# A change to a kernel

A Trainium2 kernel in raw Bass. Each change is traced through the code before it is run; then its result is given, and at the end why.

## The inputs

The reference program's inputs, by name, type and shape:

~~~text
L0_attn_x: float32 [2, 1024, 128]
L0_attn_miu_x: float32 [1, 1, 128]
L0_attn_lambda_: float32 [5, 1, 1, 128]
L0_attn_A_lora: float32 [128, 160]
L0_attn_B_lora: float32 [5, 32, 128]
L0_attn_td_miu: float32 [1, 1, 128]
L0_attn_td_A: float32 [128, 64]
L0_attn_td_B: float32 [64, 128]
L0_attn_u: float32 [2, 64]
L0_attn_Wr: float32 [128, 128]
L0_attn_Wk: float32 [128, 128]
L0_attn_Wv: float32 [128, 128]
L0_attn_Wg: float32 [128, 128]
L0_attn_Wo: float32 [128, 128]
L0_attn_gn_gamma: float32 [128]
L0_attn_gn_beta: float32 [128]
L0_ffn_router_w: float32 [128, 16]
L0_ffn_w1: float32 [16, 128, 256]
L0_ffn_b1: float32 [16, 256]
L0_ffn_w2: float32 [16, 256, 128]
L0_ffn_b2: float32 [16, 128]
L0_c: float32 [2, 128]
L0_wmod: float32 [128, 768]
L1_attn_Wq: float32 [128, 512]
L1_attn_Wk: float32 [128, 512]
L1_attn_Wv: float32 [128, 512]
L1_attn_Wo: float32 [512, 128]
L1_ffn_gate_w: float32 [8, 128]
L1_ffn_w1: float32 [8, 128, 704]
L1_ffn_w2: float32 [8, 704, 128]
L1_ffn_w3: float32 [8, 128, 704]
L1_c: float32 [2, 128]
L1_wmod: float32 [128, 768]
~~~

## The kernel

This version passes the check below. Parts that the changes do not touch are left out, as marked.

~~~python
from contextlib import ExitStack
import numpy as np
import concourse.bass as bass
from concourse import mybir
F32 = mybir.dt.float32
I32 = mybir.dt.int32
U32 = mybir.dt.uint32
ALU = mybir.AluOpType
ACT = mybir.ActivationFunctionType
AX = mybir.AxisListType
P = 128
BATCH, SEQ, C = 2, 1024, 128
CHUNKS = SEQ // P
TILES = BATCH * CHUNKS
LN_EPS = 1e-5
RW_HEADS, RW_DIM = 2, 64
LORA = 32
MIXES = 5
TD_RANK = 64
LEAF = 32
GN_EPS = 1e-5 * RW_HEADS
LEVELS = 7
# ... lines 23 to 29 stand in the diff
PAY0 = C
HL_HEADS, HL_DIM = 16, 32
GROUPS = HL_HEADS * HL_DIM // P
HPG = P // HL_DIM
GAMMA = 0.99
# ... lines 35 to 48 left out
PAY = C + 4
MAIN1 = FULL1 * P
EXPERT1 = 2 * F1 + (FULL1 + 1) * C
def shape_constants():
    i = np.arange(P)
    row, col = i[:, None], i[None, :]
    parts = {}
    parts["ident"] = (row == col)
    parts["before"] = (row < col)
    parts["ones"] = np.ones((P, P))
    parts["head2"] = (row // RW_DIM == col // RW_DIM)
    parts["causal"] = np.concatenate([row <= col, row < col, row <= col], axis=1)
    parts["decay_row"] = np.broadcast_to(GAMMA ** (col + 1.0), (P, P))
    parts["decay_out"] = GAMMA ** (row + 1.0)
    parts["decay_inv"] = GAMMA ** -(row + 1.0)
    s, t = row % LEAF, np.arange(LEAF)[None, :]
    leaf = [(s // 2 == t // 2) & (s <= t)]
    for m in (2, 4, 8, 16):
        leaf.append((s // (2 * m) == t // (2 * m)) & (s % (2 * m) < m) & (t % (2 * m) >= m))
    parts["leaf"] = np.concatenate(leaf, axis=1)
# ... lines 69 to 75 stand in the diff
    parts["base4"] = (row == 0) * CAP1 * np.arange(E1_LIVE)[None, :]
    parts["spare1"] = 2 * BATCH * SEQ + row + P * np.arange(2)[None, :]
    at, cols = {}, 0
    for name, a in parts.items():
        at[name] = (cols, cols + a.shape[1])
        cols += a.shape[1]
    return at, np.concatenate([np.asarray(a, np.float32) for a in parts.values()], axis=1)
CONST_AT, _ = shape_constants()
CONST_COLS = max(b for _, b in CONST_AT.values())
def bass_adaln_stack(nc, t, out):
    ctx = ExitStack()
    with ctx:
        def sb(name, shape, dt=F32):
            return ctx.enter_context(nc.sbuf_tensor(name, shape, dt))
        def sem(name):
            return ctx.enter_context(nc.semaphore(name))
        const = sb("const", [P, CONST_COLS])
        def cst(name):
            a, b = CONST_AT[name]
            return const[:, a:b]
        x_sb = sb("x_sb", [P, TILES, C])
# ... lines 97 to 102 left out
        bank = [quad[:, i, :] for i in range(4)]
        bank.append(None)
        pair = ctx.enter_context(nc.psum_tensor("pair", [P, 1024], F32))
        bank[4] = ctx.enter_context(nc.psum_tensor("bank6", [P, 512], F32))
        bank.append(ctx.enter_context(nc.psum_tensor("bank7", [P, 512], F32)))
        W1 = {n: sb(f"hla_w{n}", [P, HL_HEADS * HL_DIM]) for n in "qkv"}
        W1["o"] = sb("hla_wo", [P, GROUPS, C])
        s_w1 = sem("s_w1")
        blank = sb("blank", [P, 2, PAY])
        s_fill = sem("s_fill1")
# ... lines 113 to 118 stand in the diff
        rstd0 = sb("rstd0", [P, TILES])
        h_pay = sb("h_pay", [P, TILES, PAY0])
        h_all = h_pay[:, :, 0:C]
        router = sb("router", [P, E0])
# ... lines 123 to 126 left out
        yt = sb("e_yt", [P, TILES, C])
        weight = sb("router_weight", [P, TILES])
        slot0 = sb("slot_of_token", [P, TILES], U32)
        s_back = [sem(f"s_back{c}") for c in range(CHUNKS)]
        mx0 = sb("r_mx", [P, TILES, 8])
        oh0 = sb("r_oh", [P, TILES, E0])
        idf0 = sb("r_idf", [P, TILES])
        place0 = sb("r_place", [P, TILES])
        s_sent0, s_wall = sem("r_s_sent"), sem("s_wall")
        W0T = {n: sb(n, shape) for n, (shape, _) in rwkv_parameters(t).items()}
        halves = [pair[:, 0:512], pair[:, 512:1024]]
        wall = sb("wall", [P, E0, W0])
        with nc.cleanup_on_exit():
            rwkv_phase(nc, t, const, x_sb, x_bc, eps_pow, mod_col, mod_row, bank, pair, cst, W0T, mv0, rstd0, W1, s_w1,
                       s_w2, sbw, h_all, blank, s_fill, router, s_router, gate, s_gate,
                       wall, s_wall, mx0, oh0, idf0, place0, slot0, s_sent0)
        with nc.sbuf_tensor("hT_all", [P, TILES, P], F32) as hT_all:
            with nc.cleanup_on_exit():
                expert_phase(nc, t, const, bank + halves, cst, wall, s_wall, oh0, idf0, place0, s_sent0, mx0, gate, gate_rows,
                             s_gate, yt, weight, slot0, s_back)
                layer1_phase(nc, t, const, x_sb, x_bc, eps_pow, sbw[:, 1], mod_col, mod_row, quad, bank, pair, cst,
                             hT_all, W1, s_w1, s_w2, s_fill, gate_rows, yt, weight, slot0, s_back, wall, h_all,
# ... lines 149 to 166 left out
def rwkv_phase(nc, t, const, x_sb, x_bc, eps_pow, mod_col, mod_row, bank, pair, cst, W0T, mv, rstd, W1, s_w1, s_w2,
               sbw_all, h_all, blank, s_fill, router, s_router, gate, s_gate1, wall, s_wall, mx, oh, idf, place,
               slot, s_sent):
    with ExitStack() as ctx:
        def sb(name, shape, dt=F32):
            return ctx.enter_context(nc.sbuf_tensor(name, shape, dt))
        def sem(name):
            return nc.alloc_semaphore(name)
# ... lines 175 to 185 left out
        s_rows, s_clamp, s_sbw, s_set = sem("s_rows"), sem("s_clamp"), sem("s_sbw"), sem("s_set")
# ... lines 187 to 281 left out
        s_slab = [sem(f"s_slab{g}") for g in range(len(SLABS))]
# ... lines 283 to 294 left out
        def _(sp):
# ... lines 296 to 326 left out
            sp.dma_start(staged[TAIL1:P, :, 2 * F1 + MAIN1:],
                         blank[TAIL1:P, 0:1, 0:C].to_broadcast([P - TAIL1, E1_LIVE, C])).then_inc(s_w2, 16)
            regions = t["moe0_slots"][0:E0 * REGION, :].rearrange("(e s k p) n -> s k p e n", e=E0, k=2, p=P)
            for g, slabs in enumerate(SLABS):
                for s in slabs:
                    for k in range(2):
                        sp.dma_start(regions[s, k], blank[:, 0:1, 0:C].to_broadcast([P, E0, C])).then_inc(s_slab[g], 16)
# ... lines 334 to 340 stand in the diff
        def start(eng, i):
            if not isinstance(i, int) or i:
                eng.wait_ge(s_state, i * 3)
            eng.wait_ge(s_gT, i + 1)
        def steps(eng, front, step, tail):
            front()
            step(0, 0, True, False)
            for j in range(0, CHUNKS // 2 - 1):
                step(j * 2 + 1, 1, True, True)
                step(j * 2 + 2, 0, True, True)
            step(CHUNKS - 1, 1, False, True)
            for part in tail:
                part(CHUNKS - 1, 1)
        @block.vector
        def _(dve):
# ... lines 356 to 373 left out
            def columns(layer):
                dve.wait_ge(s_cols, layer + 1)
                cols = bank[3][:, layer * 4:(layer + 1) * 4].rearrange("p (n b) -> p n b", n=2)
                for n in range(2):
                    dve.tensor_scalar(mod_col[:, layer, n, :], cols[:, n, :], float(n), None, ALU.add).then_inc(s_colv, 1)
            def gate_rows_of(layer):
                dve.wait_ge(s_rows, 2 * layer + 1)
# ... lines 381 to 392 left out
            def norm_rows_of(layer):
                dve.wait_ge(s_rows, 2 * layer + 2)
                srows = bank[4 + layer][:, :].rearrange("p (k b n) -> p k b n", k=2, b=BATCH)
                for k in range(2):
                    dve.tensor_scalar(sbw_all[:, layer, k], srows[:, k], float(k), None, ALU.add).then_inc(s_sbw, 1)
# ... lines 398 to 421 left out
            def front():
# ... lines 423 to 440 left out
            def statistics(n, q):
# ... lines 442 to 447 left out
            def normalise(n, q):
# ... lines 449 to 452 left out
            def output(n, q):
                dve.wait_ge(s_o, n + 1)
                dve.wait_ge(s_iter, n + 1)
                dve.scalar_tensor_tensor(out=gated[:, :, :], in0=bank[4][:, 0:N].rearrange("p (b n) -> p b n", b=BATCH),
                                         scalar=0.5, in1=mod_row[:, 0, 0], op0=ALU.mult, op1=ALU.mult)\
                    .then_inc(s_gated, 1)
            def moe_input(n, q):
                dve.wait_ge(s_iter, n + 2)
                for b in range(BATCH):
                    dve.bn_stats(nst[:, b, :], x_bc[:, b, bass.ds(n, 1), :]).then_inc(s_nst, 1)
# ... lines 463 to 495 left out
            def one_hot(k):
                tiles, at, count = span(k)
                dve.wait_ge(s_ridx, at.stop + k)
                dve.tensor_copy(idf[:, at], idx[:, at, 0]).then_inc(s_ridx, 1)
                dve.wait_ge(s_ridx, at.stop + k + 1)
                dve.tensor_tensor(oh[:, at, :], cst("iota16")[:, None, :].to_broadcast([P, count, E0]),
                                  idf[:, at, None].to_broadcast([P, count, E0]), ALU.is_equal).then_inc(s_roh, 1)
            def place_of(k):
# ... lines 504 to 506 left out
                dve.tensor_tensor(places[:, at, :], ranked, oh[:, at, :], ALU.mult).then_inc(s_place, 1)
                dve.wait_ge(s_place, k * 2 + 1)
                dve.tensor_reduce(place[:, at], places[:, at, :], AX.X, ALU.add).then_inc(s_place, 1)
            def step(i, q, prepare, tail):
# ... lines 511 to 521 left out
                for m in lv:
# ... lines 523 to 528 left out
                    dve.tensor_tensor(halves(rl[m + 1], m)[:, :, 1], halves(rl[m], m)[:, :, 1],
                                      tp[:, :, 0:1].to_broadcast([P, N >> (m + 1), 1 << m]), ALU.mult).then_inc(s_r, 1)
# ... lines 531 to 539 left out
                    if m == 4:
# ... lines 541 to 545 left out
                        if tail:
                            output(i - 1, 1 - q)
# ... lines 548 to 556 left out
                dve.tensor_tensor(prod[:, :, :], scores[:, :, 0:160],
                                  cst("leaf")[:, None, :].to_broadcast([P, 4, 160]), ALU.mult).then_inc(s_prod, 1)
                dve.wait_ge(s_prod, i + 1)
                dve.tensor_reduce(leafs[:, :, :], prod[:, :, :].rearrange("p u (l n) -> p u n l", n=LEAF), AX.X,
                                  ALU.add).then_inc(s_leaf, 1)
                dve.wait_ge(s_leaf, i + 1)
                for k in range(4):
                    rows = slice(k * LEAF, (k + 1) * LEAF)
                    dve.tensor_copy(att[rows, :, rows], leafs[rows, :, :]).then_inc(s_att, 1)
                if i == CHUNKS - 1:
                    place_of(1)
                if tail:
                    moe_input(i - 1, 1 - q)
# ... lines 570 to 572 left out
                dve.tensor_tensor(kv[:, :, :], bank[5][:, N:2 * N].rearrange("p (b n) -> p b n", b=BATCH),
                                  cst("head2")[:, None, :].to_broadcast([P, BATCH, P]), ALU.mult).then_inc(s_state, 1)
# ... lines 575 to 578 left out
            def last_but_one(n, q):
                chosen(2, range(12, 14))
                one_hot(2)
            def place_last_but_one(n, q):
                place_of(2)
            def route_last(n, q):
# ... lines 585 to 591 stand in the diff
            pool.sem_inc(s_iter, 1)
            def difference(n):
                pool.wait_ge(s_ht, n * 2 + 2)
                pool.wait_ge(s_xn, n * 3 + 1)
                pool.tensor_tensor(dxa[:, :, :], hT[:, :, 0:P], hT[:, :, 1:], ALU.subtract).then_inc(s_dxa, 1)
# ... lines 597 to 607 left out
            def front():
                pool.memset(eps_pow[:, :], -0.5).then_inc(s_set, 1)
                pool.memset(blank[:, :, :], 0.0).then_inc(s_set, 1)
# ... lines 611 to 615 left out
                pool.tensor_copy(blank[:, :, C], cst("spare1")).then_inc(s_set, 1)
# ... lines 617 to 628 left out
            def add(n, q):
                pool.wait_ge(s_gated, n + 1)
                pool.tensor_tensor(x_bc[:, :, bass.ds(n, 1), :], x_bc[:, :, bass.ds(n, 1), :],
# ... lines 632 to 638 left out
            place_cb = place[:, :].rearrange("p (c b) -> p c b", b=BATCH)
            def slots_of(k):
# ... lines 641 to 643 left out
                for g, slabs in enumerate(SLABS):
                    if a <= slabs[0] < b:
                        pool.wait_ge(s_slab[g], 16 * (2 * len(slabs) + (g == len(SLABS) - 1)))
                pool.wait_ge(s_slot, k + 1)
            def send(tiles):
                for n in tiles:
                    c = n % BATCH * CHUNKS + n // BATCH
                    pool.indirect_dma_start(out=t["moe0_slots"], out_offset=bass.IndirectOffsetOnAxis(
                        ap=slot[:, c:c + 1], axis=0), in_=h_all[:, c, :], in_offset=None).then_inc(s_sent, 16)
            def step(i, q, prepare, tail):
# ... lines 654 to 699 left out
        def _(act):
# ... lines 701 to 718 left out
            def lora_tanh(n):
                act.wait_ge(s_lora, n + 1)
                act.activation(lh[:, :], bank[1][:, 0:N], ACT.Tanh).then_inc(s_lh, 1)
                rows = slice(3 * LORA, 4 * LORA)
                act.activation(lh4[rows, :], bank[1][rows, N:2 * N], ACT.Tanh).then_inc(s_lh, 1)
# ... lines 724 to 742 left out
            def front():
# ... lines 744 to 762 left out
            def step(i, q, prepare, tail):
# ... lines 764 to 803 left out
        def _(pe):
# ... lines 805 to 811 left out
            def rows(layer, parts, out):
# ... lines 813 to 817 left out
                last.then_inc(s_rows, 1)
# ... lines 819 to 828 left out
            def mix(n):
# ... lines 830 to 832 left out
                for f in range(4):
                    rows = slice(f * LORA, (f + 1) * LORA)
                    pe.matmul(mixed(f), b_pad[rows, f, :], lh[rows, :], start=True, stop=True,
                              tile_position=(f * LORA, 0))
                rows = slice(3 * LORA, 4 * LORA)
# ... lines 838 to 857 left out
            def front():
# ... lines 859 to 877 left out
            def leaf_scores(slot, k_op, r_op):
                for u in range(4):
                    h, b = u // 2, u % 2
                    rows = slice(h * RW_DIM, (h + 1) * RW_DIM)
# ... lines 882 to 886 left out
            def transpose_heads(n, q):
                pe.wait_ge(s_yn, n * 4 + 4)
                for b in range(BATCH):
                    last = pe.transpose(bank[4][:, N + b * P:N + (b + 1) * P], yn[:, b, :], cst("ident"))
                last.then_inc(s_zt, 1)
            def keep_busy(count, of=4):
                for _ in range(count):
                    pe.matmul(bank[of][:, 0:N], cst("ident"), const[:, 0:N], start=True, stop=True)
            def output(n, q):
                pe.wait_ge(s_zg, n + 1)
                for b in range(BATCH):
                    last = pe.matmul(bank[4][:, b * P:(b + 1) * P], zT[:, b, :], wT[:, 4, :], start=True, stop=True)
                last.then_inc(s_o, 1)
# ... lines 900 to 904 left out
            def logits(n):
                pe.wait_ge(s_router, 16)
                pe.wait_ge(s_rht, n + 1)
                for b in range(BATCH):
                    last = pe.matmul(bank[2][:, 256 + b * E0:256 + (b + 1) * E0], hTr[:, b, :], router[:, :], start=True,
                                     stop=True)
                last.then_inc(s_rlog, 1)
            def ranks_before(k):
                a, b = BATCHES[k]
                out, first, count = bank[3 if k == 0 else 1], a * BATCH, (b - a) * BATCH
# ... lines 915 to 922 left out
            def ranks(k):
                a, b = BATCHES[k]
                out, first, count = bank[3 if k == 0 else 1], a * BATCH, (b - a) * BATCH
# ... lines 926 to 933 left out
            def step(i, q, prepare, tail):
# ... lines 935 to 976 left out
                for b in range(BATCH):
                    for k in (0, 2):
                        s0 = b * P + k * LEAF
                        for h in range(RW_HEADS):
                            rows, at = slice(h * RW_DIM, (h + 1) * RW_DIM), (h * BATCH + b) * 256
                            pe.matmul(pair[k * LEAF:(k + 1) * LEAF, at + 224:at + 256],
                                      kl[5][rows, s0:s0 + LEAF], rl[5][rows, s0 + LEAF:s0 + 2 * LEAF], start=True,
                                      stop=True, tile_position=(h * RW_DIM, k * LEAF))
                for b in range(BATCH):
                    for h in range(RW_HEADS):
                        rows, at = slice(h * RW_DIM, (h + 1) * RW_DIM), (h * BATCH + b) * 256
                        last = pe.matmul(pair[0:64, at + 160:at + 224], kl[6][rows, b * P:b * P + 64],
                                         rl[6][rows, b * P + 64:b * P + 128], start=True, stop=True,
# ... lines 990 to 1001 left out
                else:
                    ranks_before(1)
                    ranks(1)
                    keep_busy(2, 3)
# ... lines 1006 to 1017 left out
                pe.wait_ge(s_ktm, i + 1)
                for b in range(BATCH):
                    last = pe.matmul(bank[5][:, N + b * P:N + (b + 1) * P], ktm[:, b, :], v_sb[:, b, :], start=True,
                                     stop=True, skip_group_check=True)
# ... lines 1022 to 1038 stand in the diff
            steps(pe, front, step, (drain,))
# ... lines 1040 to 1046 stand in the diff
    with ExitStack() as ctx:
        def sb(name, shape, dt=F32):
            return ctx.enter_context(nc.sbuf_tensor(name, shape, dt))
        def sem(name):
# ... lines 1051 to 1068 stand in the diff
        limit = sb("r_limit", [P, TILES])
        wdyn = sb("e_w", [P, EXTRA0, W0])
# ... lines 1071 to 1084 stand in the diff
        block = ctx.enter_context(nc.Block())
        def tr(k):
            return bank[k][:, 2 * P:3 * P]
        def down(k):
            return bank[k][:, 3 * P:4 * P]
        def weights(n):
            return wall[:, n, :] if n < E0 else wdyn[:, n - E0, :]
        @block.sync
        def _(sp):
            firsts = t["moe0_slots"][0:E0 * REGION, :].rearrange("(e r) n -> r e n", e=E0)[0:P]
            def load_weights(d):
# ... lines 1096 to 1134 stand in the diff
        def _(act):
            act.wait_ge(s_grow, 1)
            act.activation(gate_rows[:, :, :], bank[6][:, 0:E1_LIVE * C].rearrange("p (e n) -> p e n", e=E1_LIVE),
                           ACT.Copy).then_inc(s_growc, 1)
            act.activation(weight[:, :], mx[:, :, 0], ACT.Exp, scale=-1.0).then_inc(s_exp, 1)
            for n in range(ALL):
                act.wait_ge(e_up, n + 1)
                for f in range(2):
                    act.activation(hid[n % DEPTH][:, f, :], bank[n % DEPTH][:, f * P:(f + 1) * P], ACT.Gelu,
# ... lines 1144 to 1149 stand in the diff
            dve.tensor_scalar(cnt_i[:, :], cnt_i[:, :], 7, None, ALU.logical_shift_right).then_inc(s_step, 1)
            dve.wait_ge(s_step, 2)
            dve.tensor_copy(extra[:, :], cnt_i[:, :]).then_inc(s_step, 1)
            dve.wait_ge(s_step, 3)
            dve.tensor_tensor(extra[:, :], extra[:, :], cst("first16"), ALU.subtract).then_inc(s_step, 1)
            dve.wait_ge(s_step, 4)
            dve.tensor_scalar(extra[:, :], extra[:, :], 0.0, None, ALU.max).then_inc(s_step, 1)
            dve.wait_ge(s_step, 5)
# ... lines 1158 to 1178 stand in the diff
            dve.wait_ge(s_exp, 2)
            dve.reciprocal(weight[:, :], weight[:, :]).then_inc(s_exp, 1)
            def inputs(n):
                dve.wait_ge(e_xt, n + 1)
# ... lines 1183 to 1191 stand in the diff
                    dve.scalar_tensor_tensor(out=begin[:, :], in0=begin[:, :], scalar=float(P), in1=cst("shift16"),
# ... lines 1193 to 1213 stand in the diff
                if n + 2 < ALL:
                    inputs(n + 2)
                if n >= 3:
                    results(n - 3)
                if 0 <= n - 8 <= 4:
                    move(n - 8)
# ... lines 1220 to 1234 stand in the diff
                    pe.wait_ge(s_x[[b > n for _, b in LOADS].index(True)], 16)
                else:
                    pe.wait_ge(s_xd[n - E0], 16)
                if n >= DEPTH:
                    pe.wait_ge(e_y, n - DEPTH + 1)
                if n == 6:
                    pe.wait_ge(s_growc, 1)
                if n == 7:
                    pe.wait_ge(s_step, 1)
                pe.transpose(tr(n % DEPTH), xg[:, n % E0, :], cst("ident")).then_inc(e_xt, 1)
            def up(n):
# ... lines 1246 to 1250 left out
                for f in range(2):
                    last = pe.matmul(bank[n % DEPTH][:, f * P:(f + 1) * P], weights(n)[:, f * P:(f + 1) * P],
                                     xgT[n % DEPTH][:, :], start=True, stop=True)
                last.then_inc(e_up, 1)
            def down_product(n):
                pe.wait_ge(e_gelu, 2 * n + 2)
                for f in range(2):
                    pe.matmul(down(n % DEPTH), hid[n % DEPTH][:, f, :], weights(n)[:, F0 + f * P:F0 + (f + 1) * P],
                              start=(f == 0), stop=False)
                pe.matmul(down(n % DEPTH), weights(n)[:, W0 - 1:W0].to_broadcast([P, P]), cst("ident"), start=False,
                          stop=True).then_inc(e_down, 1)
            for n in range(-2, ALL + 3):
                if n + 2 < ALL:
                    transpose(n + 2)
                if 0 <= n < ALL:
# ... lines 1266 to 1268 left out
            pe.wait_ge(e_y, ALL - 1)
            for _ in range(14):
                pe.matmul(bank[0][:, 0:2 * P], cst("ident"), const[:, 0:2 * P], start=True, stop=True)
def layer1_phase(nc, t, const, x_sb, x_bc, eps_pow, sbw, mod_col, mod_row, quad, bank, pair, cst, hT_all, W, s_w1, s_w2,
                 s_fill, gate_rows, yt, weight, slot0, s_back, wall, h_all, out):
    with ExitStack() as ctx:
        def sb(name, shape, dt=F32):
            return ctx.enter_context(nc.sbuf_tensor(name, shape, dt))
        def sem(name):
            return nc.alloc_semaphore(name)
# ... lines 1279 to 1302 left out
        E = E1_LIVE
# ... lines 1304 to 1312 left out
        idf = sb("g_idf", [P, BATCH, 2])
        oh = sb("g_oh", [P, BATCH, 2, E])
        ohs = sb("g_ohs", [P, BATCH, E])
        cum = sb("g_cum", [P, BATCH, E])
        place = sb("g_place", [P, BATCH, 2, E])
# ... lines 1318 to 1330 left out
        ends = sb("g_ends", [1, E])
        step_of = sb("g_step_of", [1, E])
        le = sb("g_le", [1, TABLE1, E])
        ln = sb("g_ln", [1, TABLE1, E])
        te = sb("g_te", [1, TABLE1])
# ... lines 1336 to 1365 left out
        s_cnt, s_tab, s_table = sem("g_s_cnt"), sem("g_s_tab"), sem("g_s_table")
        NT, NB = ALL1, 3
# ... lines 1368 to 1370 left out
        xg = [sb(f"f_xg{k}", [P, 2, PAY]) for k in range(NB)]
# ... lines 1372 to 1376 left out
        yg = [sb(f"f_y{k}", [P, 2, C]) for k in range(2)]
# ... lines 1378 to 1394 left out
        def live(i, k, d, last=UNITS):
# ... lines 1396 to 1400 left out
        def steps(eng, step):
            step(0, -2)
            step(0, -1)
            for i in range(2):
                for k in range(PER):
                    step(i, k)
            for n in range(0, CHUNKS - 3):
                for k in range(PER):
                    step(n + 2, k)
            for k in range(PER + 3):
                step(CHUNKS - 1, k)
# ... lines 1412 to 1443 left out
        def _(pe):
# ... lines 1445 to 1584 left out
            def step(i, k):
# ... lines 1586 to 1598 left out
                if (i, k) == COUNT:
                    pe.wait_ge(r_cum, ROUTED1 * 2)
                    pe.wait_ge(s_ac, UNITS + 1)
                    pe.matmul(left[:, 3 * P:3 * P + E], cst("ones"), cum[:, 0, :], start=True,
                              stop=True).then_inc(s_cnt, 1)
# ... lines 1604 to 1608 left out
            def turn(n):
# ... lines 1610 to 1614 left out
                for k in range(halves(n)):
                    rows = xg[n % NB][:, k, 0:C] if n < TILES1 else pays[(CHUNKS - 1) % 2][:, k, 0, 0:C]
# ... lines 1617 to 1633 left out
            def down(n):
                w = wt[n % NB]
                pe.wait_ge(f_hid, block_of(n + 1, 0))
                if n == 0:
                    pe.wait_ge(f_blank, 2)
                for k in range(halves(n)):
                    if n:
                        pe.wait_ge(f_y, before(n - 1) + min(k + 1, halves(n - 1)))
                    cols = slice(k * P, (k + 1) * P)
                    for f in range(FULL1):
                        pe.matmul(acc[k], hid[n % 2][:, f, cols], w[:, 2 * F1 + f * C:2 * F1 + (f + 1) * C],
                                  start=(f == 0), stop=False)
                    pe.matmul(acc[k], hid[n % 2][:, FULL1, cols], w[:, 2 * F1 + MAIN1:], start=False,
                              stop=True).then_inc(f_down, 1)
# ... lines 1648 to 1664 left out
        def _(act):
# ... lines 1666 to 1672 left out
            def step(i, k):
# ... lines 1674 to 1742 left out
        def _(dve):
# ... lines 1744 to 1775 left out
            def stats(m):
                dve.wait_ge(s_x, m * BATCH + 2 * BATCH)
                for b in range(BATCH):
                    dve.bn_stats(nst[:, b, :], x_bc[:, b, bass.ds(m, 1), :]).then_inc(r_st, 1)
# ... lines 1780 to 1783 left out
            def normalise(m):
# ... lines 1785 to 1796 left out
            def logits(m):
                dve.wait_ge(r_gl, m * 2 + 2)
                for b in range(BATCH):
                    dve.tensor_reduce(lg[:, b, 0:E], gprod[:, b, :, :], AX.X, ALU.add).then_inc(r_lg, 1)
            def top2(m, count=True):
# ... lines 1802 to 1811 left out
                dve.tensor_copy(idf[:, :, :], idx[:, :, 0:2]).then_inc(r_idf, 1)
                dve.wait_ge(r_idf, m + 1)
                dve.tensor_tensor(oh[:, :, :, :],
                                  cst("iota16")[:, None, None, 0:E].to_broadcast([P, BATCH, 2, E]),
                                  idf[:, :, :, None].to_broadcast([P, BATCH, 2, E]), ALU.is_equal).then_inc(r_oh, 1)
# ... lines 1817 to 1819 left out
                dve.tensor_tensor(ohs[:, :, :], oh[:, :, 0, :], oh[:, :, 1, :], ALU.add).then_inc(r_ohs, 1)
                dve.wait_ge(r_ohs, m + 1)
                dve.tensor_tensor(cum[:, 1, :], cum[:, 0, :], ohs[:, 0, :], ALU.add).then_inc(r_cum, 1)
            def ranked(m):
# ... lines 1824 to 1827 left out
                dve.tensor_tensor(place[:, :, :, :], oh[:, :, :, :],
                                  right[:, 232:240].rearrange("p (b e) -> p b e", b=BATCH)[:, :, None, :]
                                  .to_broadcast([P, BATCH, 2, E]), ALU.mult).then_inc(r_place, 1)
# ... lines 1831 to 1847 left out
            def step(i, k):
# ... lines 1849 to 1884 left out
                if (i, k) == COUNT:
                    dve.wait_ge(s_cnt, 1)
                    dve.tensor_scalar(cnt_i[:, :], left[0:1, 3 * P:3 * P + E], float(P - 1), None, ALU.add)\
                        .then_inc(s_tab, 1)
            def early_table():
# ... lines 1890 to 1896 left out
                dve.tensor_scalar(full_base[:, :], full_e[:, :], float(CAP1), None, ALU.mult).then_inc(s_full, 1)
# ... lines 1898 to 1904 left out
            def table():
# ... lines 1906 to 1913 left out
                dve.tensor_copy(ends[:, :], cnt_i[:, :]).then_inc(s_tab, 1)
# ... lines 1915 to 1917 left out
                dve.scalar_tensor_tensor(out=nunit[:, :], in0=cst("iota16")[0:1, 0:E], scalar=-float(UNIT),
                                         in1=ends[:, :], op0=ALU.mult, op1=ALU.add).then_inc(s_tab, 1)
# ... lines 1920 to 1929 left out
                dve.tensor_tensor_scan(pair_ends[:, :], cst("ones")[0:1, 0:E], npair[:, :], 0.0, ALU.mult,
                                       ALU.add).then_inc(s_tab, 1)
                dve.wait_ge(s_tab, 10)
                dve.tensor_scalar(taken[:, 1:], pair_ends[:, :], float(WIDE1), None, ALU.min).then_inc(s_tab, 1)
# ... lines 1934 to 1941 left out
                dve.tensor_tensor_scan(ends[:, :], cst("ones")[0:1, 0:E], rest[:, :], 0.0, ALU.mult,
                                       ALU.add).then_inc(s_tab, 1)
                dve.wait_ge(s_tab, 15)
                for part, of, size in ((wide, pair_ends, WIDE1), (narrow, ends, NARROW1)):
                    dve.tensor_tensor(le[:, part, :], of[:, None, :].to_broadcast([1, size, E]),
                                      cst("iota_tile")[0:1, part, None].to_broadcast([1, size, E]),
                                      ALU.is_le).then_inc(s_tab, 1)
                dve.wait_ge(s_tab, 17)
                dve.tensor_reduce(te[:, :], le[:, :, :], AX.X, ALU.add).then_inc(s_tab, 1)
# ... lines 1951 to 1955 left out
                dve.tensor_reduce(bt[:, :], ln[:, :, :], AX.X, ALU.add).then_inc(s_tab, 1)
                dve.tensor_scalar(expert_of[:, :], te[:, :], float(E - 1), None, ALU.min).then_inc(s_tab, 1)
# ... lines 1958 to 1975 left out
                dve.tensor_scalar(row_of[:, wide], rt[:, wide], float(T1), None, ALU.mult).then_inc(s_tab, 1)
                dve.wait_ge(s_tab, 27)
                dve.tensor_scalar(row_of[:, narrow], rt[:, narrow], float(P), None, ALU.mult).then_inc(s_table, 1)
# ... lines 1979 to 2044 left out
        def _(pool):
# ... lines 2046 to 2052 left out
                pool.tensor_tensor(hT[b][:, None, :], hT_bc[:, b, bass.ds(i, 1), :], cst("ones")[:, None, :],
                                   ALU.mult).then_inc(s_hT, 1)
# ... lines 2055 to 2068 left out
            def products(m):
                for b in range(BATCH):
                    pool.wait_ge(r_h, m * BATCH + (b + 1))
                    pool.tensor_tensor(gprod[:, b, :, :], gate_rows[:, :, :],
                                       pays[m % 2][:, b, 0:1, 0:C].to_broadcast([P, E, C]), ALU.mult).then_inc(r_gl, 1)
            def payload(m):
# ... lines 2075 to 2078 left out
                pool.tensor_scalar(pay[:, :, :, C], pay[:, :, :, C], float(4 * P), None, ALU.add).then_inc(r_pay, 1)
# ... lines 2080 to 2092 left out
            for q in range(2):
                pool.tensor_scalar(pays[q][:, :, :, C], cst("pair").rearrange("p (b k) -> p b k", b=BATCH),
                                   float(2 * P * (q - 1)), None, ALU.add).then_inc(s_gset, 1)
# ... lines 2096 to 2143 left out
            def tokens(n):
# ... lines 2145 to 2147 left out
                pool.tensor_copy(token_of[n % 2][:, 0:halves(n)], xg[n % NB][:, 0:halves(n), C]).then_inc(f_tok, 1)
# ... lines 2149 to 2162 left out
            for b in range(BATCH):
# ... lines 2164 to 2168 left out
                pool.tensor_tensor(back[b][:, :, 0, :], back[b][:, :, 0, :],
                                   mod_row[:, 1, 1, b:b + 1, :].to_broadcast([P, ROUTED1, C]), ALU.mult).then_inc(f_sum, 1)
# ... lines 2171 to 2173 left out
        def _(sp):
# ... lines 2175 to 2187 left out
            def load(n):
                s = halves(n)
                rows, at = (full_row, n) if n < EARLY1 else (row_of, entry(n))
                row = sp.value_load(rows[0:1, at:at + 1], min_val=0, max_val=SLOTS1 - s * P)
# ... lines 2192 to 2215 left out
            rows = out.rearrange("b (c p) n -> b p c n", p=P)
            for b in range(BATCH):
                sp.wait_ge(f_sum, b * 3 + 3)
                sp.dma_start(rows[b][:, 0:ROUTED1, :], x_sb[:, b * CHUNKS:b * CHUNKS + ROUTED1, :]).then_inc(f_out, 16)
            for b in range(BATCH):
                sp.wait_ge(f_last, BATCH + b + 1)
                sp.dma_start(rows[b][:, ROUTED1, :], x_sb[:, b * CHUNKS + ROUTED1, :]).then_inc(f_out, 16)
# ... lines 2223 to 2266 left out
        t[name] = nc.dram_tensor(name, (SLOTS, C), F32, kind="Internal").ap()
# ... lines 2268 to 2271 left out
~~~

## The check

Each version is built for the chip and then run in the instruction-level simulator with its race detector on. The run must end, and the outputs must be finite and agree with the reference within bounds. A version can fail by a data race, a semaphore race, a deadlock, NaN or inf, wrong values, a read of memory that it has not written, or a refusal by the build. The simulator fills memory that was never written with NaN and refuses most reads of bytes that still belong to an earlier tile. The race detector takes semaphore waits and drains, with what follows from them, as order. Queue order serves between TensorE's matmuls and transposes, except in the row-tile case below; on another engine it does not order a compute instruction's write after an earlier compute instruction's read, whatever the distance. It also counts as data races, when nothing orders them, two engines on one PSUM bank and 32-partition quadrant, reads included; two matmuls from different row tiles of one tiling mode into one bank and quadrant; and two Pool instructions in which different Q7 cores both read or both write the same 16 partitions, the cores being counted from each operand's start partition. A wait on an engine's compute instruction covers its earlier compute instructions. Most reads of SBUF or PSUM bytes last written under another tensor's name are refused, padding included.

## Change 1, to the kernel above

~~~diff
--- before.py
+++ after.py
@@ -23,7 +23,7 @@
 E0, F0 = 16, 256
 EXTRA0 = (BATCH * SEQ - 1) // P
 REGION = BATCH * SEQ
-SLOTS = E0 * REGION + (2 * EXTRA0 + 1) * P
+SLOTS = E0 * REGION + (EXTRA0 + 1) * P
 BATCHES = ((0, 4), (4, 6), (6, 7), (7, 8))
 SLABS = ((0,), (1, 2), (3, 4), (5, 6, 7))
 W0 = 2 * F0 + 3
@@ -69,7 +69,8 @@
     parts["iota16"] = np.broadcast_to(np.arange(E0), (P, E0))
     parts["iota15"] = np.broadcast_to(np.arange(EXTRA0), (P, EXTRA0))
     parts["first16"] = np.broadcast_to(REGION // P * np.arange(E0) + 1, (P, E0))
-    parts["shift16"] = np.broadcast_to(E0 * REGION + EXTRA0 * P - REGION * np.arange(E0), (P, E0))
+    parts["shift16"] = np.broadcast_to(REGION - P - P * np.arange(E0), (P, E0))
+    parts["lane15"] = np.broadcast_to(row + P, (P, EXTRA0))
     parts["base16"] = (row == 0) * REGION * np.arange(E0)[None, :]
     parts["iota_tile"] = np.broadcast_to(np.concatenate([np.arange(WIDE1), np.arange(NARROW1)]), (P, TABLE1))
     parts["pair"] = 2 * (row + SEQ * np.repeat(np.arange(BATCH), 2) - P) + np.tile(np.arange(2), BATCH)
@@ -113,6 +114,7 @@
         t["moe1_slots"] = nc.dram_tensor("moe1_slots", (SLOTS1, PAY), F32, kind="Internal").ap()
         t["moe1_out"] = nc.dram_tensor("moe1_out", (2 * BATCH * SEQ + T1, C), F32, kind="Internal").ap()
         t["moe1_w"] = nc.dram_tensor("moe1_w", (E1_LIVE, P, EXPERT1), F32, kind="Internal").ap()
+        t["moe0_out"] = nc.dram_tensor("moe0_out", ((E0 + EXTRA0) * P, C), F32, kind="Internal").ap()
         t["moe0_slots"] = nc.dram_tensor("moe0_slots", (SLOTS, PAY0), F32, kind="Internal").ap()
         s_w2 = sem("s_w2")
         mv0 = sb("mv0", [P, TILES, 2])
@@ -334,7 +336,7 @@
                 if g == 1:
                     sp.dma_start(wall[:, :, :], t["experts0"].rearrange("e p n -> p e n")).then_inc(s_wall, 16)
             sp.dma_start(t["moe0_slots"][E0 * REGION:, :].rearrange("(q p) n -> p q n", p=P),
-                         blank[:, 0:1, 0:C].to_broadcast([P, 2 * EXTRA0 + 1, C])).then_inc(s_slab[len(SLABS) - 1], 16)
+                         blank[:, 0:1, 0:C].to_broadcast([P, EXTRA0 + 1, C])).then_inc(s_slab[len(SLABS) - 1], 16)
             slots = t["moe1_slots"].rearrange("(q k p) n -> k p q n", k=2, p=P)
             for k in range(2):
                 sp.dma_start(slots[k], blank[:, k:k + 1, :].to_broadcast([P, SLOTS1 // T1, PAY])).then_inc(s_fill, 16)
@@ -585,7 +587,7 @@
                 chosen(3, range(14, 16))
                 one_hot(3)
                 place_of(3)
-            steps(dve, front, step, (statistics, last_but_one, normalise, place_last_but_one, output, moe_input,
+            steps(dve, front, step, (statistics, normalise, last_but_one, output, place_last_but_one, moe_input,
                                      route_last))
         @block.gpsimd
         def _(pool):
@@ -1022,17 +1024,16 @@
                 last.then_inc(s_kv, 1)
             def drain(n, q):
                 transpose_h(n - 1)
+                logits(n - 1)
+                keep_busy(2, 3)
+                transpose_heads(n, q)
                 pe.wait_ge(s_place, 3)
                 ranks_before(2)
-                logits(n - 1)
-                keep_busy(2, 3)
+                output(n, q)
                 ranks(2)
-                transpose_heads(n, q)
-                keep_busy(4, 3)
-                output(n, q)
                 pe.wait_ge(s_place, 5)
                 ranks_before(3)
-                keep_busy(5, 3)
+                keep_busy(2, 3)
                 transpose_h(n)
                 logits(n)
                 ranks(3)
@@ -1040,7 +1041,7 @@
 def gather_results(pool, t, yt, slot, c, s_back):
     for b in range(BATCH):
         n = b * CHUNKS + c
-        pool.indirect_dma_start(out=yt[:, n, :], out_offset=None, in_=t["moe0_slots"],
+        pool.indirect_dma_start(out=yt[:, n, :], out_offset=None, in_=t["moe0_out"],
                                 in_offset=bass.IndirectOffsetOnAxis(ap=slot[:, n:n + 1], axis=0)).then_inc(s_back[c], 16)
 def expert_phase(nc, t, const, bank, cst, wall, s_wall, oh, idf, place, s_sent, mx, gate, gate_rows, s_gate, yt,
                  weight, slot, s_back):
@@ -1051,18 +1052,19 @@
             return nc.alloc_semaphore(name)
         ALL = E0 + EXTRA0
         DEPTH = len(bank)
-        HALF = 4
         LOADS = ((0, 2), (2, 4), (4, 8), (8, 12), (12, 16))
-        AT = E0 * REGION + (EXTRA0 + 1) * P
+        STORES = [(a, min(a + 4, ALL)) for a in range(0, ALL, 4)]
         cnt_i = sb("r_cnt_i", [P, E0], I32)
         extra = sb("r_extra", [P, E0])
         ends = sb("r_ends", [P, E0])
-        le = sb("r_le", [1, EXTRA0, E0])
-        skipped = sb("r_skipped", [1, EXTRA0, E0])
-        te = sb("r_te", [1, EXTRA0])
-        first = sb("r_first", [1, EXTRA0])
+        le = sb("r_le", [P, EXTRA0, E0])
+        skipped = sb("r_skipped", [P, EXTRA0, E0])
+        te = sb("r_te", [P, EXTRA0])
+        first = sb("r_first", [P, EXTRA0])
         expert = sb("expert_of_tile", [1, EXTRA0], I32)
-        row = sb("row_of_tile", [1, EXTRA0], I32)
+        rows = sb("rows_of_tile", [P, EXTRA0], U32)
+        total = sb("r_total", [P, E0])
+        home = sb("r_home", [P, TILES])
         begin = sb("r_begin", [P, E0])
         moves = sb("r_moves", [P, TILES, E0])
         moved = sb("r_moved", [P, TILES])
@@ -1071,14 +1073,13 @@
         xg = sb("e_xg", [P, E0, C])
         xgT = [sb(f"e_xgT{k}", [P, P]) for k in range(DEPTH)]
         hid = [sb(f"e_hid{k}", [P, 2, P]) for k in range(DEPTH)]
-        yg = sb("e_yg", [P, E0, C])
+        yg = sb("e_yg", [P, ALL, C])
         s_cnt, s_step, s_tile, s_exp = sem("r_s_cnt"), sem("r_s_step"), sem("r_s_tile"), sem("r_s_exp")
         s_x = [sem(f"e_s_x{g}") for g in range(len(LOADS))]
         s_move, s_slot = sem("r_s_move"), sem("r_s_slot")
         s_xd = [sem(f"e_s_xd{d}") for d in range(EXTRA0)]
         s_wt = [sem(f"e_s_wt{d}") for d in range(EXTRA0)]
-        s_out = [sem(f"e_s_out{g}") for g in range(E0 // HALF)]
-        s_outd = sem("e_s_outd")
+        s_out, s_total, s_rows = sem("e_s_out"), sem("r_s_total"), sem("r_s_rows")
         e_xt, e_xc, e_up, e_gelu, e_down, e_y = (sem("e_s_xt"), sem("e_s_xc"), sem("e_s_up"), sem("e_s_gelu"),
                                                  sem("e_s_down"), sem("e_s_y"))
         s_grow, s_growc = sem("e_s_grow"), sem("e_s_growc")
@@ -1096,39 +1097,26 @@
                 e = sp.value_load(expert[0:1, d:d + 1], min_val=0, max_val=E0 - 1)
                 sp.dma_start(wdyn[:, d, :], t["experts0"][bass.ds(e, 1), :, :].rearrange("e p n -> p (e n)"))\
                     .then_inc(s_wt[d], 16)
-            def load_x(d):
-                r = sp.value_load(row[0:1, d:d + 1], min_val=0, max_val=E0 * REGION + EXTRA0 * P)
-                sp.wait_ge(e_xt, d + 1)
-                sp.dma_start(xg[:, d, :], t["moe0_slots"][bass.ds(r, P), :]).then_inc(s_xd[d], 16)
-            def store(g):
-                sp.wait_ge(e_y, (g + 1) * HALF)
-                sp.dma_start(firsts[:, g * HALF:(g + 1) * HALF, :], yg[:, g * HALF:(g + 1) * HALF, :])\
-                    .then_inc(s_out[g], 16)
-            def store_extra(a, b):
-                sp.wait_ge(e_y, E0 + b)
-                sp.dma_start(t["moe0_slots"][AT + a * P:AT + b * P, :].rearrange("(k p) n -> p k n", p=P),
-                             yg[:, a:b, :]).then_inc(s_outd, 16)
             sp.wait_ge(s_sent, 16 * TILES)
             for g, (a, b) in enumerate(LOADS):
                 sp.dma_start(xg[:, a:b, :], firsts[:, a:b, :]).then_inc(s_x[g], 16)
-            sp.wait_ge(s_tile, 2)
-            for d in range(EXTRA0 // 2):
+            sp.wait_ge(s_tile, 1)
+            for d in range(EXTRA0):
                 load_weights(d)
-            for d in range(EXTRA0):
-                load_x(d)
-                if d + EXTRA0 // 2 < EXTRA0:
-                    load_weights(d + EXTRA0 // 2)
-                if d >= 2 * HALF and d % HALF == 0:
-                    store(d // HALF - 2)
-            store(2)
-            store(3)
-            for a, b in ((0, 4), (4, 8), (8, 12), (12, EXTRA0)):
-                store_extra(a, b)
+            for a, b in STORES:
+                sp.wait_ge(e_y, b)
+                sp.dma_start(t["moe0_out"][a * P:b * P, :].rearrange("(k p) n -> p k n", p=P), yg[:, a:b, :])\
+                    .then_inc(s_out, 16)
         @block.gpsimd
         def _(pool):
-            for g in range(E0 // HALF):
-                pool.wait_ge(s_out[g], 16)
-            pool.wait_ge(s_outd, 16 * 4)
+            pool.wait_ge(s_sent, 16 * TILES)
+            pool.wait_ge(s_rows, 1)
+            for d in range(EXTRA0):
+                pool.wait_ge(e_xt, d + 1)
+                pool.indirect_dma_start(out=xg[:, d, :], out_offset=None, in_=t["moe0_slots"],
+                                        in_offset=bass.IndirectOffsetOnAxis(ap=rows[:, d:d + 1], axis=0))\
+                    .then_inc(s_xd[d], 16)
+            pool.wait_ge(s_out, 16 * len(STORES))
             pool.wait_ge(s_slot, 1)
             gather_results(pool, t, yt, slot, 0, s_back)
         @block.scalar
@@ -1144,6 +1132,7 @@
                                    bias=weights(n)[:, 2 * F0 + f:2 * F0 + f + 1]).then_inc(e_gelu, 1)
         @block.vector
         def _(dve):
+            dve.tensor_reduce(total[:, :], oh[:, :, :].rearrange("p c e -> p e c"), AX.X, ALU.add).then_inc(s_total, 1)
             dve.wait_ge(s_cnt, 1)
             dve.tensor_scalar(cnt_i[:, :], bank[7][:, 0:E0], float(P - 1), None, ALU.add).then_inc(s_step, 1)
             dve.wait_ge(s_step, 1)
@@ -1158,21 +1147,22 @@
             dve.tensor_tensor_scan(ends[:, :], cst("ones")[:, 0:E0], extra[:, :], 0.0, ALU.mult,
                                    ALU.add).then_inc(s_step, 1)
             dve.wait_ge(s_step, 6)
-            dve.tensor_tensor(le[:, :, :], ends[0:1, None, :].to_broadcast([1, EXTRA0, E0]),
-                              cst("iota15")[0:1, :, None].to_broadcast([1, EXTRA0, E0]), ALU.is_le).then_inc(s_step, 1)
+            dve.tensor_tensor(le[:, :, :], ends[:, None, :].to_broadcast([P, EXTRA0, E0]),
+                              cst("iota15")[:, :, None].to_broadcast([P, EXTRA0, E0]), ALU.is_le).then_inc(s_step, 1)
             dve.wait_ge(s_step, 7)
             dve.tensor_reduce(te[:, :], le[:, :, :], AX.X, ALU.add).then_inc(s_step, 1)
-            dve.tensor_tensor(skipped[:, :, :], le[:, :, :], extra[0:1, None, :].to_broadcast([1, EXTRA0, E0]),
+            dve.tensor_tensor(skipped[:, :, :], le[:, :, :], extra[:, None, :].to_broadcast([P, EXTRA0, E0]),
                               ALU.mult).then_inc(s_step, 1)
             dve.wait_ge(s_step, 9)
-            dve.tensor_scalar(expert[:, :], te[:, :], float(E0 - 1), None, ALU.min).then_inc(s_tile, 1)
+            dve.tensor_scalar(expert[:, :], te[0:1, :], float(E0 - 1), None, ALU.min).then_inc(s_tile, 1)
             dve.tensor_reduce(first[:, :], skipped[:, :, :], AX.X, ALU.add).then_inc(s_step, 1)
-            dve.scalar_tensor_tensor(out=te[:, :], in0=te[:, :], scalar=float(REGION // P), in1=cst("iota15")[0:1, :],
+            dve.scalar_tensor_tensor(out=te[:, :], in0=te[:, :], scalar=float(REGION // P), in1=cst("iota15"),
                                      op0=ALU.mult, op1=ALU.add).then_inc(s_step, 1)
             dve.wait_ge(s_step, 11)
             dve.tensor_tensor(te[:, :], te[:, :], first[:, :], ALU.subtract).then_inc(s_step, 1)
             dve.wait_ge(s_step, 12)
-            dve.tensor_scalar(row[:, :], te[:, :], 1.0, float(P), ALU.add, ALU.mult).then_inc(s_tile, 1)
+            dve.scalar_tensor_tensor(out=rows[:, :], in0=te[:, :], scalar=float(P), in1=cst("lane15"), op0=ALU.mult,
+                                     op1=ALU.add).then_inc(s_rows, 1)
             dve.tensor_tensor(begin[:, :], ends[:, :], extra[:, :], ALU.subtract).then_inc(s_step, 1)
             dve.wait_ge(s_exp, 1)
             dve.tensor_scalar(weight[:, :], weight[:, :], 1.0, None, ALU.add).then_inc(s_exp, 1)
@@ -1183,9 +1173,7 @@
                 dve.tensor_copy(xgT[n % DEPTH][:, :], tr(n % DEPTH)).then_inc(e_xc, 1)
             def results(n):
                 dve.wait_ge(e_down, n + 1)
-                if n >= E0:
-                    dve.wait_ge(s_out[(n - E0) // HALF], 16)
-                dve.tensor_copy(yg[:, n % E0, :], down(n % DEPTH)).then_inc(e_y, 1)
+                dve.tensor_copy(yg[:, n, :], down(n % DEPTH)).then_inc(e_y, 1)
             def move(n):
                 if n == 0:
                     dve.wait_ge(s_step, 13)
@@ -1193,21 +1181,23 @@
                                              op0=ALU.mult, op1=ALU.add).then_inc(s_move, 1)
                     dve.tensor_scalar(limit[:, :], idf[:, :], float(REGION), float(P), ALU.mult, ALU.add)\
                         .then_inc(s_move, 1)
+                    dve.scalar_tensor_tensor(out=home[:, :], in0=idf[:, :], scalar=float(P - REGION), in1=place[:, :],
+                                             op0=ALU.mult, op1=ALU.add).then_inc(s_move, 1)
                 elif n == 1:
                     dve.wait_ge(s_move, 1)
                     dve.tensor_tensor(moves[:, :, :], oh[:, :, :],
                                       begin[:, None, :].to_broadcast([P, TILES, E0]), ALU.mult).then_inc(s_move, 1)
                 elif n == 2:
-                    dve.wait_ge(s_move, 3)
+                    dve.wait_ge(s_move, 4)
                     dve.tensor_reduce(moved[:, :], moves[:, :, :], AX.X, ALU.add).then_inc(s_move, 1)
                     dve.tensor_tensor(limit[:, :], place[:, :], limit[:, :], ALU.is_ge).then_inc(s_move, 1)
                 elif n == 3:
-                    dve.wait_ge(s_move, 5)
+                    dve.wait_ge(s_move, 6)
                     dve.tensor_tensor(moved[:, :], moved[:, :], limit[:, :], ALU.mult).then_inc(s_move, 1)
-                    dve.wait_ge(s_move, 6)
-                    dve.tensor_tensor(moved[:, :], moved[:, :], place[:, :], ALU.add).then_inc(s_move, 1)
+                    dve.wait_ge(s_move, 7)
+                    dve.tensor_tensor(moved[:, :], moved[:, :], home[:, :], ALU.add).then_inc(s_move, 1)
                 elif n == 4:
-                    dve.wait_ge(s_move, 7)
+                    dve.wait_ge(s_move, 8)
                     dve.tensor_copy(slot[:, :].rearrange("p (b c) -> p c b", b=BATCH),
                                     moved[:, :].rearrange("p (c b) -> p c b", b=BATCH)).then_inc(s_slot, 1)
             for n in range(-2, ALL + 3):
@@ -1220,15 +1210,14 @@
         @block.tensor
         def _(pe):
             pe.matmul(bank[7][:, 0:E0], cst("ones"), cst("base16"), start=True, stop=False)
-            for n in range(TILES):
-                last = pe.matmul(bank[7][:, 0:E0], cst("ones"), oh[:, n, :], start=False, stop=(n == TILES - 1))
-            last.then_inc(s_cnt, 1)
+            pe.wait_ge(s_total, 1)
+            pe.matmul(bank[7][:, 0:E0], cst("ones"), total[:, :], start=False, stop=True).then_inc(s_cnt, 1)
             pe.wait_ge(s_gate, 16)
             for e in range(E1_LIVE):
                 last = pe.matmul(bank[6][:, e * C:(e + 1) * C], gate[:, e:e + 1].to_broadcast([P, P]), cst("ident"),
                                  start=True, stop=True)
             last.then_inc(s_grow, 1)
-            for _ in range(6):
+            for _ in range(2):
                 pe.matmul(bank[5][:, 0:2 * P], cst("ident"), const[:, 0:2 * P], start=True, stop=True)
             def transpose(n):
                 if n < E0:
~~~

### Trace

1. Hunks in order.
- `SLOTS` becomes 32768+2048 rows.
- `shift16` is redefined and `lane15` (p+128) is added.
- DRAM `moe0_out` is added, 31·128 rows.
- The tail fill of `moe0_slots` shrinks to 16 tiles, still on `s_slab[3]`.
- The DVE tail is reordered.
- PE `drain` is reordered (banks 1, 2, 3, 4; `s_place`).
- `gather_results` reads `moe0_out`.
- `le`, `skipped`, `te`, `first` get 128 partitions; `rows` (U32), `total`, `home`, `STORES` are new.
- `yg` gets 31 slots; `s_out`, `s_total`, `s_rows` are single semaphores.
- SP loses `load_x`, `store`, `store_extra`; Pool gathers the extra tiles into `xg`.
- DVE reduces `oh` into `total`.
- The table is computed on all partitions; `s_tile` gets one increment.
- `results` loses its `s_out` wait.
- `move` gains `home` and renumbers `s_move`.
- PE counts from `total`; the warm-up matmuls drop from 6 to 2.

2. Can the tail deadlock (n=7)? PE `logits(6)` needs `moe_input(6)`, issued in DVE's last step. `transpose_heads(7)` waits `s_yn` 32; DVE `normalise` now comes second and has no PE `drain` work printed ahead of it. `chosen(2)` follows `logits(6)`. DVE `output` waits `s_o` 8, which PE `output(7)` gives before `ranks(2)`. `place_of(2)` follows `ranks(2)` and raises `s_place` to 5, then 6. PE's `wait_ge(s_place, 5)` comes after `ranks(2)`. The printed chain is acyclic. The producer of `s_zg` and the Pool and ACT tails are left out.

3. Do the tail's PSUM banks collide? `place_of(k)` increments to 2k+1 on its read of the ranks. `ranks_before(2)` writes bank[1] after `wait_ge(s_place, 3)`, the read by `place_of(1)`. `ranks_before(3)` follows `s_place` 5. `logits(6)` (bank[2]) and `keep_busy(2, 3)` now precede the wait on 3. `logits(6)` waits `s_rht` 7, which by its name and index derives from `moe_input(6)`, placed after `place_of(1)` on DVE; the linking lines are left out. Bank[3] was read by `place_of(0)`, which precedes both. `logits(7)` rewrites bank[2] after `s_place` 5, and that increment covers the earlier `chosen(2)`. DVE reads bank[4] behind `s_o` 8, and `ranks(2)` meanwhile writes bank[1]. No printed pair shares a bank unordered.

4. The count. `total[p,e]` sums `oh` over 16 tiles; the matmul reads it after `wait_ge(s_total, 1)`. Both matmuls write `bank[7][:, 0:16]`, start then accumulate, giving 2048e + count on every partition. `oh` was written in the previous block, the boundary that PE's unwaited reads relied on. DVE reads bank[7] after `s_cnt`, and transpose 7 rewrites it after `s_step` 1. The next DVE instruction touches neither `oh` nor `total`.

5. The table. `s_step` increments are unchanged: `le` 7, `te` 8, `skipped` 9, `first` 10, `te` 11, `te` 12, `begin` 13. `ends` and `extra` are valid on all 128 partitions, and all inputs start at partition 0. `rows` is written after `wait_ge(s_step, 12)`. `expert` gives the only `s_tile` increment and SP waits for 1.
One pair has no wait: `expert` reads `te[0:1]`, and two instructions later `scalar_tensor_tensor(out=te...)` writes it. No printed line closes it. The overlapping bytes are partition 0 only, before and after, since the widened write meets no read on partitions 1 to 127; the change adds no conflicting byte. It stays as a residual doubt.

6. Is `rows` in bounds and written? rows = 128·(16·te + d − first) + p + 128. A live tile, e=3, first extra: 6144+128+p, ranks 128 to 255. With no extras, te=16 and first=0: d=0 gives 32896+p; d=14, p=127 gives 270·128+255 = 34815 = `SLOTS`−1. The fills cover 8 slabs × 2 × 128 = 2048 rows per region plus 16 tail tiles, and Pool's wait on `s_slab[3]` still counts 16·(6+1). All values are below 2^24, so the fp32 result is exact when cast to U32.

7. The Pool gathers. They follow `s_sent` 256 and `s_rows` 1. Gather d overwrites `xg[:, d]` after `e_xt` d+1, the transpose that read that slot, itself behind `s_x`. Transpose 16+d waits `s_xd[d]` 16: n=16 takes d=0, n=30 takes d=14. Each gather has its own semaphore. Indirect DMA from the Pool queue into SBUF is the path the Trainium skill, "DMA: Bandwidth & Descriptors", names for it. Nothing writes `moe0_slots` in this phase any more. `s_rows` depends only on `s_cnt`, so no cycle with PE arises.

8. Stores and removed waits. `STORES` = (0,4) … (24,28), (28,31): eight DMAs, each after `e_y` b, the last after 31. Their rows are disjoint and cover all 3968 rows. The same skill page warns that a shared DMA semaphore can pass an intermediate count early; the single wait is for 128, the full total, which only all eight completions meet. The removed `s_out` wait in `results` guarded reuse of `yg` slots; with index n each slot is written once. The removed SP `e_xt` wait moved to Pool (step 7). Weight loads keep `s_wt[d]`. The later `gather_results` calls are left out.

9. Slot arithmetic. place = 2048e + rank, so home = 128e + rank. For rank < 128 `limit` is 0 and the slot is tile e, row rank. For rank ≥ 128: 128·begin + 1920 − 128e + 128e + rank = 128·(16+begin) + rank − 128. Example e=3, begin=2, rank=130: 2306, tile 18, row 2; tile 18 is d=2, the first extra tile of expert 3. The maximum stays below 31·128.

10. `s_move`. n=0 gives 1, 2, 3; n=1 waits 1 (`begin`) and gives 4; n=2 waits 4, covering `limit`, `home` and `moves`, and gives 5, 6; n=3 waits 6, gives 7, waits 7, gives 8; n=4 waits 8. All increments come from DVE. The write of `slot` follows the sends through `s_sent`, `s_x`, `e_xt`, and Pool reads it after `s_slot`.

11. Space and names. `yg` grows by 7680 bytes; `total`, `home` and `lane15` add under 200. The widened tiles reserve the same bytes per partition. The total cannot be formed. The names in the closing `dram_tensor` loop are left out.

12. Weighing. No fault certain on any schedule was found. The possible ones, in order: the unwaited `te` pair of step 5, which the change does not widen; a tail cycle or bank overlap through the omitted ACT and Pool lines. The riskiest new access is the Pool gather into `xg[:, d]`, closed by `pool.wait_ge(e_xt, d + 1)` and `pool.wait_ge(s_rows, 1)`. The forecast is that the version passes.

Verdict before the run: it passes the check (chance of passing: 68 in 100).

### Result

The version failed with a data race.

~~~text
RaceCondition: Single-core race (core 0)
WRITE(r_te) without proper synchronization with prior op READ(r_te) which is DVE instruction #574, but this WRITE is only synchronized with DVE instructions through #573.
Prior Instruction I-4117 : DVE TensorScalarPtr wait:S[r_s_step]>=9 out=[dt.int32@expert_of_tile_set:[[15, 1], [1, 15]]] in=[dt.float32@r_te_set:[[15, 1], [1, 15]], 15] op0=AluOpType.min reverse0=False op1=AluOpType.bypass reverse1=False apply_transpose=False is_tensor_scalar_addr=False is_scalar_tensor_tensor=False is_tensor_tensor_scan=False negate_second_output=False  update:S[r_s_tile]++1
Current Instruction I-4119 : DVE TensorScalarPtr out=[dt.float32@r_te_set:[[15, 128], [1, 15]]] in=[dt.float32@r_te_set:[[15, 128], [1, 15]], 16, dt.float32@const_set+1202:[[1307, 128], [1, 15]]] op0=AluOpType.mult reverse0=False op1=AluOpType.add reverse1=False apply_transpose=False is_tensor_scalar_addr=False is_scalar_tensor_tensor=True is_tensor_tensor_scan=False negate_second_output=False  update:S[r_s_step]++1
~~~

## Trying a fix

Step 5 found this pair: `r_te` is read by #574, I-4117, and written by I-4119. The wait `S[r_s_step]>=9` covers only #573. Widening the write to 128 partitions set it off. I-4117 raises `s_tile`, so DVE must wait for that before the write.

~~~diff
--- before.py
+++ after.py
@@ -1157,4 +1157,5 @@
             dve.tensor_scalar(expert[:, :], te[0:1, :], float(E0 - 1), None, ALU.min).then_inc(s_tile, 1)
             dve.tensor_reduce(first[:, :], skipped[:, :, :], AX.X, ALU.add).then_inc(s_step, 1)
+            dve.wait_ge(s_tile, 1)
             dve.scalar_tensor_tensor(out=te[:, :], in0=te[:, :], scalar=float(REGION // P), in1=cst("iota15"),
                                      op0=ALU.mult, op1=ALU.add).then_inc(s_step, 1)
~~~

The `expert` instruction completes its read of `te` before `s_tile` reaches 1, so the in-place write is then ordered after it. That instruction precedes the new wait on DVE and depends on nothing after it, so no cycle arises, and no semaphore count changes. The remaining risk is a second fault hidden behind this one, in the Pool gathers, the reordered tail or left-out lines; the printed waits there hold, so a pass is likely. Chance of passing: 86 in 100.

The patched version passed the check.

The run confirms that the wait removes the reported race and that no hidden fault fails the check; the patched version was not run on a chip. The patch cures the fault. It gives up the freedom to start the rewrite of `te` before `expert` completes. Placing the wait before `first` would serve too. "Widening the write to 128 partitions set it off" is likely, but no run isolates it. "covers only #573" should read "through #573".

## Why change 1 failed

The rule comes from the check's description: outside TensorE, queue order does not order a compute instruction's write after an earlier compute instruction's read, whatever the distance.

No printed wait or drain protects this pair in the passing kernel either. There `te` was `[1, EXTRA0]` and both accesses covered the same pattern. That difference is likely why the pair is reported only now.

Harm on a chip is unsettled.

The trace in hindsight. Step 5 wrote "No printed line closes it", then set the pair aside: "the change adds no conflicting byte. It stays as a residual doubt." It assumed that a pair tolerated in the passing kernel stays tolerated while the overlapping bytes are unchanged. The check's rule names no such exemption, and the diff alters both accesses: the read becomes `te[0:1, :]` and `te` grows to `[P, EXTRA0]`. An open pair on edited accesses pointed to a data race.

Step 12's "which the change does not widen" is false of the write, which went from 1 partition to 128. Its "No fault certain on any schedule was found" missed that a missing wait is absent on every schedule.

The counts in steps 5, 6, 8, 9, 10 and 11 hold on recount. The second doubt, the reordered tail, is unchanged in the patched version, which passed the simulator; that settles nothing about the chip.

To carry over. When a change alters the shape or slice of a tile that one instruction reads and a later instruction of the same engine, TensorE apart, overwrites, look for a wait or a drain that covers the reader before the write. If there is none and the two accesses no longer cover the same pattern, count it as a race even where the earlier version passed without one.
